# Two attention layers with conditioned normalization and SwiGLU over 16 batch entries

A Trainium2 kernel in raw Bass, and a series of changes to it. Each change is traced through the code, then its result is given.

The kernel pipelines 32 work items, 16 batch entries through two layers, over steps -3 to 33; `stages(s)` says which layer's item is in which stage, and each step has eight slots. Every engine runs its own queue, the four compute engines with the same slot loop: the tensor engine does projections, scores, value sums and transposes, the scalar engine exponentials and evacuations, the vector engine maxima and splits, Pool low parts and Newton steps, and the sync queue the DMAs. Two PSUM work banks are shared by all small uses: `bank_uses` lists them in order, `k % 2` picks the bank, and `work_full` and `work_free` count fills and releases. Exponentiated scores pass through the 8-slot ring `E`, guarded by `s2_full`, `exp_done` and `pv_done`. Other buffers are ordered by counting semaphores, most of whose targets follow from the item number.

## The inputs

The reference program's inputs, by name, type and shape:

~~~text
x: float32 [16, 256, 256]
cond_256: float32 [16, 64]
mask_SxS_bk1: bool [256, 256]
L0_cond_Wq: float32 [256, 256]
L0_cond_Wk: float32 [256, 256]
L0_cond_Wv: float32 [256, 256]
L0_cond_Wo: float32 [256, 256]
L0_cond_g1w: float32 [256, 64]
L0_cond_g1b: float32 [256]
L0_cond_b1w: float32 [256, 64]
L0_cond_b1b: float32 [256]
L0_cond_g2w: float32 [256, 64]
L0_cond_g2b: float32 [256]
L0_cond_b2w: float32 [256, 64]
L0_cond_b2b: float32 [256]
L0_cond_gate_w: float32 [1024, 256]
L0_cond_hid_w: float32 [1024, 256]
L0_cond_out_w: float32 [256, 1024]
L1_cond_Wq: float32 [256, 256]
L1_cond_Wk: float32 [256, 256]
L1_cond_Wv: float32 [256, 256]
L1_cond_Wo: float32 [256, 256]
L1_cond_rms_scale: float32 [256]
L1_cond_Wc: float32 [512, 64]
L1_cond_bc: float32 [512]
~~~

## The kernel

This version passes the check below. Parts that the changes do not touch are left out, as marked.

~~~python
from contextlib import ExitStack
import concourse.bass as bass
from concourse import mybir
F32 = mybir.dt.float32
F32R = mybir.dt.float32r
BF16 = mybir.dt.bfloat16
I32 = mybir.dt.int32
U8 = mybir.dt.uint8
ACT = mybir.ActivationFunctionType
ALU = mybir.AluOpType
AX_X = mybir.AxisListType.X
P = 128
B = 16
T = 256
D = 256
H = 16
DH = D // H
HID = 1024
FC = D // P
TC = T // P
HC = HID // P
DT = 64
EPS = 1e-6
SCORE_SCALE = DH ** -0.5
PARTS = 6 * DH
ROWS = PARTS + 3
SLOTS = 8
UNITS = 16
E_RING = 8
VW = 32
NEG = -1.0e38
CLAMP = 5.0e37
RSQRT_MAGIC = float(0x5F3759DF)
NEWTON_OPS = 12
BRANCH = B - 1
SHIFT_OPS = 4
FIRST, LAST = -3, 2 * B + 1
C_G1, C_B1, C_G2, C_B2, C_SHIFT, C_SCALE = 0, 2, 4, 6, 8, 10
CCH = 12
def stages(s):
    def layer(n):
        return None if n < 0 or n >= 2 * B else n // B
    at = {"N": s + 3, "A": s + 2, "V": s + 1, "B1": s + 1, "B2": s, "C": s - 1}
    found = {k: layer(n) for k, n in at.items()}
    found["C2"] = 0 if layer(s - 2) == 0 else None
    found["C3"] = 0 if layer(s - 3) == 0 else None
    found["R"] = 1 if layer(s - 2) == 1 else None
    return found
def q_slot(L, later=0):
    return None if L["A"] is None else 1 - L["A"] + later
def bank_uses(L):
    uses = []
    for g in range(SLOTS):
        if g == 0 and L["A"] == 1:
            uses.append("Q")
        if g == 0 and L["B2"] is not None:
            uses.append("sh1")
        if g == 1 and L["C"] is not None:
            uses += ["T1a", "T1b"]
        if g == 1 and L["A"] == 0:
            uses.append("Q")
        if g == 2 and L["C"] is not None:
            uses.append("T2")
        if g == 3 and L["C"] is not None:
            uses.append("Wo")
        if g == q_slot(L, 1):
            uses.append("K")
        if g == 1 and L["R"] is not None:
            uses.append("bcR")
        if g == 3 and L["V"] is not None:
            uses.append("V")
        if g == 5:
            uses += ["ms"] * (L["N"] == 0 or L["C"] is not None) + ["sh0"] * (L["B1"] is not None)
        if L["C2"] is not None:
            uses.append(f"F{g}")
        if g == 6:
            uses += ["bcC"] * (L["C"] == 0) + ["bcN"] * (L["N"] == 0)
    return uses
USES_BEFORE = {FIRST: 0}
# ... lines 80 to 87 left out
    def n(self, ahead):
        return self.s + ahead
    def last(self):
        return Step(self.s0 - 1, self.turn, self.full)
    def bank(self, use):
        k = USES_BEFORE[self.s0] + bank_uses(self.L).index(use)
        before = k // 2
        if self.turn is not None:
            per = (USES_BEFORE[self.s0 + 2] - USES_BEFORE[self.s0]) // 2
            before = self.turn * per + before
        return k % 2, before
def key_halves(layer, full):
    return (1,) if layer == 1 and not full else (0, 1)
def after(eng, sem, count):
    if isinstance(count, int) and count <= 0:
        return
    eng.wait_ge(sem, count)
# ... lines 105 to 127 left out
def build(nc, xT, w0, w_ffn, w_out, w1, condT, cond_w, cond_b, rms_scale, mask, maskT, yT):
    ctx = ExitStack()
    with ctx:
        def sb(name, shape, dt):
            return ctx.enter_context(nc.sbuf_tensor(name, shape, dt))
        def pb(name):
            return ctx.enter_context(nc.psum_tensor(name, [P, 512], F32))
        def sem(name):
            return ctx.enter_context(nc.semaphore(name))
        X = sb("X", [P, B, FC, T], F32)
# ... lines 138 to 147 left out
        E = sb("E", [P, E_RING, 2 * T], F32)
# ... lines 149 to 196 left out
        scr = [nc.dram_tensor(f"scr{i}", (2, 6 * DH, 8 * T), BF16, kind="Internal").ap() for i in range(2)]
        m_scr = [nc.dram_tensor(f"m_scr{i}", (24, T), BF16, kind="Internal").ap() for i in range(2)]
# ... lines 199 to 246 left out
        RAW = [
# ... lines 248 to 256 left out
        SWAPS = {(13, 4): 0, (13, 6): 1, (14, 4): 2, (16, 4): 3}
        def flat(ap):
            return ap.rearrange("p a b -> p (a b)")
        block = ctx.enter_context(nc.Block())
        @block.sync
        def _(sp):
# ... lines 263 to 266 left out
            for i, (src, _, _) in enumerate(RAW):
# ... lines 268 to 271 left out
                if i == 1:
# ... lines 273 to 275 left out
                    sp.dma_start(rest[0:DT, :, :].rearrange("p a b -> p (a b)"), cond_w[:, 512:1024]).then_inc(small_loaded, 16)
                    sp.dma_start(crm[0:DT, :, :].rearrange("p a b -> p (a b)"), cond_w[:, 1024:1536]).then_inc(small_loaded, 16)
                    sp.dma_start(hf[:, 0, 0:P].bitcast(I32).rearrange("p (c t) -> p c t", c=TC), mask).then_inc(small_loaded, 16)
                    sp.dma_start(hf[:, 1, 0:P].bitcast(I32).rearrange("p (c t) -> p c t", c=TC), maskT).then_inc(small_loaded, 16)
            def write_parts(par, row, parts, written):
                for c in range(FC):
                    dst = bass.AP(scr[par].tensor, (6 * DH * c + row) * 8 * T,
                                  [[T, P], [DH * 8 * T, 3], [1, T]])
                    sp.dma_start(dst, parts[:, :, c, :]).then_inc(written, 16)
            def read_stack(par, half_):
                row = 0
                for parts in (3, 2, 1):
                    k = DH * parts
                    src = bass.AP(scr[par].tensor, half_ * 6 * DH * 8 * T,
                                  [[8 * T, k], [(6 * DH - k) * 8 * T, 2], [1, 8 * T]])
                    dst = stack[par][row:row + k, :, 8 * half_:8 * half_ + 8, :]
                    sp.dma_start(dst.rearrange("r o h t -> r o (h t)"), src).then_inc(stack_loaded[half_], 16)
                    row += k
            def store_result(n, made):
                after(sp, out_ready, made)
                sp.dma_start(yT[:, :, bass.ds(n * T, T)].rearrange("c p t -> p c t"), crm[:, :, :])\
                  .then_inc(out_stored, 16)
            def step(st):
# ... lines 299 to 315 left out
                rows_made = [None, None]
                for half_, stage in enumerate(("B1", "B2")):
                    if L[stage] is not None:
                        b, k = st.bank(f"sh{half_}")
                        rows_made[half_] = (work_free[b], held(k + 1))
                result_made = held(st.n(-2 - B) + 1)
                def rows_out(half_):
                    after(sp, shift_loaded[half_], rows_read[half_])
                    after(sp, *rows_made[half_])
                    sp.dma_start(m_scr[half_], nT[:, :]).then_inc(shift_written, 16)
                def rows_in(half_):
                    after(sp, s2_full, rows_used[half_])
                    after(sp, shift_written, rows_written[half_])
                    sp.dma_start(qst[par if half_ else 1 - par][PARTS:ROWS, 8 * half_:8 * half_ + 8, :],
                                 m_scr[half_].rearrange("(r h) t -> r h t", r=3)).then_inc(shift_loaded[half_], 16)
                def load_swap(slot):
                    m = SWAPS.get((st.s0, slot))
                    if m is not None:
                        after(sp, swap_lo, m)
                        if m == 0:
                            sp.wait_ge(n_lo, B)
                            sp.wait_ge(n_hi, B)
                        sp.dma_start(nrm[:, :, :], w1[m].rearrange("(c p) n -> p c n", p=P)).then_inc(swap_loaded, 16)
                if L["N"] == 0 and st.s0 > FIRST:
                    after(sp, x_loaded, x_before)
                    load_x(n_x)
                load_swap(4)
                if L["B2"] is not None:
                    rows_out(1)
                    rows_in(1)
                if L["A"] is not None:
                    for half_ in range(2):
                        after(sp, stack_loaded[half_], scratch_read)
                    after(sp, q_low, a_split)
                    write_parts(par, 0, qp, q_written)
                    after(sp, k_low, a_split)
                    write_parts(par, 3 * DH, kp, k_written)
                    after(sp, q_written, a_written)
                    after(sp, k_written, a_written)
                    if L["B2"] is not None:
                        after(sp, s2_full, heads_used[0])
                    read_stack(par, 0)
                load_swap(6)
                if L["R"] is not None:
                    store_result(st.n(-2 - B), result_made)
                if L["B1"] is not None:
                    rows_out(0)
                    rows_in(0)
                if L["A"] is not None:
                    if L["B2"] is not None:
                        after(sp, s2_full, heads_used[1])
                    read_stack(par, 1)
                for r in registers:
                    nc.sync.free_register(r)
            run_steps(nc.sync, step)
            sp.wait_ge(out_stored, 16 * B)
        @block.tensor
        def _(pe):
            mm = nc.tensor.matmul
            def mm3(out, lh, ll, rh, rl, first, last):
# ... lines 376 to 380 left out
            for c in range(CCH):
                src = (y, rest, crm)[c // 4][0:DT, :, :].rearrange("p a b -> p (a b)")
                last = mm(acc[:, B * c:B * (c + 1)], src[:, P * (c % 4):P * (c % 4 + 1)],
                          cT[:, 0 if c < 8 else 1, :], start=True, stop=True)
# ... lines 385 to 390 left out
            def open_bank(st, use):
                b, k = st.bank(use)
                after(pe, work_free[b], k)
                return work[b], work_full[b]
            def project_T(out, w, xh, xl, chunks=FC):
                for m in range(FC):
# ... lines 397 to 401 left out
            def scores_for_max(st, g):
                n, par = st.n(1), 1 - st.par
                if g in (0, 4):
                    after(pe, stack_loaded[g // 4], 48 * (n + 1))
                if not st.full:
                    both = g == 0 and st.s0 == BRANCH
                    after(pe, s1_free, UNITS * n + 2 * g - (1 if both else 2))
                    bank = s1ps[g % 2]
                    for qh in range(TC):
                        out = bank[:, T * qh:T * (qh + 1)]
                        mm(out.rearrange("p (h t) -> p h t", h=2), identb[:, :],
                           msk[:, qh, P:T][:, None, :].to_broadcast([P, 2, P]),
                           start=True, stop=False, skip_group_check=True)
                        for i in range(2):
                            h = 2 * g + i
                            last = mm(out[:, P * i:P * (i + 1)], qst[par][0:PARTS, h, P * qh:P * (qh + 1)],
                                      kst[par][0:PARTS, h, P:T], start=False, stop=True,
                                      skip_group_check=True)
                    last.then_inc(s1_full, 2)
                    return
                for qh in range(TC):
                    u = 2 * g + qh
                    after(pe, s1_free, UNITS * n + u - 1)
                    bank = s1ps[u % 2]
                    if st.L["B1"] == 1:
                        mm(bank[:, :].rearrange("p (h t) -> p h t", h=2), identb[:, :],
                           msk[:, qh, :][:, None, :].to_broadcast([P, 2, T]),
                           start=True, stop=False, skip_group_check=True)
                    for i in range(2):
                        h = 2 * g + i
                        last = mm(bank[:, T * i:T * (i + 1)], qst[par][0:PARTS, h, P * qh:P * (qh + 1)],
                                  kst[par][0:PARTS, h, :], start=st.L["B1"] == 0, stop=True,
                                  skip_group_check=True)
                    last.then_inc(s1_full, 1)
            def scores(st, g):
                n, par = st.n(0), st.par
                if g in (0, 4):
                    after(pe, shift_loaded[g // 4], 16 * (n + 1))
                short = st.L["B2"] == 1 and not st.full
                for kh in key_halves(st.L["B2"], st.full):
                    u = 2 * g + kh
                    both = g == 0 and st.s0 == BRANCH + 1
                    after(pe, exp_done, UNITS * n + (2 * g - 2 if short and not both else 2 * g + kh - 1 - both))
                    bank = s2ps[g % 2 if short else u % 2]
                    if st.L["B2"] == 1:
                        mm(bank[:, :].rearrange("p (h t) -> p h t", h=2), identb[:, :],
                           mskT[:, kh, :][:, None, :].to_broadcast([P, 2, T]),
                           start=True, stop=False, skip_group_check=True)
                    for i in range(2):
                        h = 2 * g + i
                        last = mm(bank[:, T * i:T * (i + 1)], kst[par][0:ROWS, h, P * kh:P * (kh + 1)],
                                  qst[par][0:ROWS, h, :], start=st.L["B2"] == 0, stop=True,
                                  skip_group_check=True)
                    last.then_inc(s2_full, 2 if short else 1)
            def values(st, j):
                n, layer = (st.n(-1), st.L["C"]) if j == 3 else (st.n(0), st.L["B2"])
                halves = key_halves(layer, st.full)
                v_of = vaug[st.par if j < 3 else 1 - st.par]
                after(pe, exp_done, UNITS * n + 4 * j + 4)
                if j % 2 == 0:
                    after(pe, oT_ready, 2 * n + j // 2)
                for kh in halves:
                    for i in range(4):
                        h = 4 * j + i
                        u = 2 * (h // 2) + kh
                        last = mm(pvps[32 * i:32 * (i + 1), T * (j % 2):T * (j % 2 + 1)],
                                  v_of[:, kh, h, :], E[:, u % E_RING, T * (h % 2):T * (h % 2 + 1)],
                                  start=kh == halves[0], stop=kh == TC - 1, skip_group_check=True)
                last.then_inc(pv_done, 1)
# ... lines 471 to 519 left out
            def output_projection(st):
                b, k = st.bank("T2")
                after(pe, work_free[b], k + 1)
                bank, full = open_bank(st, "Wo")
                project_T(bank, 3, oh, ol).then_inc(full, 1)
            def qk_projection(st, use, w):
                after(pe, n_lo, st.n(2) + 1)
                bank, full = open_bank(st, use)
                project_T(bank, w, xnh[st.par], xnl[st.par]).then_inc(full, 1)
            def mean_squares(st):
                bank, full = open_bank(st, "ms")
                jobs = []
                if st.L["N"] == 0:
                    after(pe, sq_n, st.n(3) + 1)
                    jobs.append((nrm[:, :, :], 0))
                if st.L["C"] is not None:
                    after(pe, sq_c, st.n(-1) + 1)
# ... lines 537 to 548 left out
            def shift_transpose(st, half_):
                bank, full = open_bank(st, f"sh{half_}")
                after(pe, shift_parts, 2 * st.n(1 - half_) + half_ + 1)
                out = bank[0:24, 0:P].bitcast(BF16)
                for qh in range(TC):
                    last = nc.tensor.transpose(out[:, P * qh:P * (qh + 1)],
                                               nparts[:, qh, :, :].rearrange("p r h -> p (r h)"), identb[:, :])
                last.then_inc(full, 1)
            def query_projection(st):
                if st.s0 + 2 == B:
                    pe.wait_ge(swap_lo, 2)
                qk_projection(st, "Q", 0)
            def step(st):
                L = st.L
# ... lines 563 to 566 left out
                for g in range(SLOTS):
# ... lines 568 to 571 left out
                            divide_out(st)
                        if g == 3:
                            if st.s0 - 1 == B:
                                pe.wait_ge(swap_lo, 4)
                            output_projection(st)
                    if g == 5:
                        if L["N"] == 0 or L["C"] is not None:
                            mean_squares(st)
                        if L["B1"] is not None:
                            shift_transpose(st, 0)
                    if g == 0 and L["A"] == 1:
                        query_projection(st)
                    if g == 0 and L["C"] is not None:
                        values(st, 3)
                    if L["B1"] is not None:
                        scores_for_max(st, g)
                    if L["B2"] is not None:
                        if g == 0:
                            shift_transpose(st, 1)
                        scores(st, g)
                        if g in (2, 4, 6):
                            values(st, g // 2 - 1)
                    if g == 1 and L["A"] == 0:
                        query_projection(st)
                    if g == q_slot(L, 1):
                        qk_projection(st, "K", 1)
                    if g == 1 and L["R"] is not None:
                        broadcast_rstd(st, "bcR", 2)
                    if g == 3 and L["V"] is not None:
                        if st.s0 + 1 == B:
                            pe.wait_ge(swap_lo, 3)
                        value_projection(st)
                    if L["C2"] is not None:
                        swiglu_up(st, g)
                        if g >= 2:
# ... lines 607 to 609 left out
                    if g == 6:
                        if L["C"] == 0:
                            broadcast_rstd(st, "bcC", 2)
                        if L["N"] == 0:
                            broadcast_rstd(st, "bcN", 0)
            def short():
                pe.wait_ge(flag_ready, 1)
# ... lines 617 to 619 left out
        def _(dve):
# ... lines 621 to 623 left out
            for i, (_, hi, lo) in enumerate(RAW):
                dve.wait_ge(raw_loaded[i % 2], 16 * (i // 2 + 1))
                dve.wait_ge(raw_hi, i + 1)
                v.tensor_tensor(lo, flat(raw[i % 2]), hi.bitcast(F32), ALU.subtract).then_inc(raw_lo, 1)
                if i == 0:
                    dve.wait_ge(cond_tanh, 1)
# ... lines 630 to 650 left out
            def maxima(st, g):
                n = st.n(1)
                if not st.full:
                    after(dve, s1_full, UNITS * n + 2 * g + 2)
                    v.tensor_reduce(nmax[:, g // 4, :, 2 * (g % 4):2 * (g % 4) + 2],
                                    s1ps[g % 2][:, :].rearrange("p (q h t) -> p q h t", q=2, h=2), AX_X,
                                    ALU.max, negate=True).then_inc(s1_free, 2)
                    return
                for qh in range(TC):
                    u = 2 * g + qh
                    after(dve, s1_full, UNITS * n + u + 1)
                    v.tensor_reduce(nmax[:, g // 4, qh, 2 * (g % 4):2 * (g % 4) + 2],
                                    s1ps[u % 2][:, :].rearrange("p (h t) -> p h t", h=2), AX_X, ALU.max,
                                    negate=True).then_inc(s1_free, 1)
            def shift_split(st, half_):
                n = st.n(1)
                k = 2 * n + half_
                done = SHIFT_OPS * k
                nm = nmax[:, half_, :, :]
                after(dve, s1_free, UNITS * n + 8 * half_ + 8)
                v.tensor_scalar(nm, nm, CLAMP, None, ALU.min).then_inc(shift_order, 1)
                after(dve, shift_order, done + 1)
                if half_ or st.L["B2"] is not None:
                    b, k = st.bank("sh0" if half_ else "sh1")
                    after(dve, work_full[b], k + 1)
                v.tensor_copy(nparts[:, :, 0, :], nm).then_inc(shift_order, 1)
                after(dve, shift_order, done + 2)
                v.tensor_tensor(nrest[:, :, :], nm, nparts[:, :, 0, :], ALU.subtract).then_inc(shift_order, 1)
                after(dve, shift_order, done + 3)
                v.tensor_copy(nparts[:, :, 1, :], nrest[:, :, :]).then_inc(shift_order, 1)
                after(dve, shift_order, done + 4)
                v.tensor_tensor(nparts[:, :, 2, :], nrest[:, :, :], nparts[:, :, 1, :],
                                ALU.subtract).then_inc(shift_parts, 1)
            def opened(st, use):
                b, k = st.bank(use)
                after(dve, work_full[b], k + 1)
                return work[b], work_free[b]
# ... lines 688 to 696 left out
            def o_split(st):
                bank, free = opened(st, "T2")
                after(dve, o_high, st.n(-1) + 1)
                v.tensor_tensor(flat(ol[:, :, :]), bank[:, :], flat(oh[:, :, :]).bitcast(F32), ALU.subtract)\
                 .then_inc(free, 1)
            def qk_split(st, use, parts, hi_at, high, mid, low):
                n = st.n(2)
                bank, free = opened(st, use)
                after(dve, high, n + 1)
                after(dve, k_low if use == "Q" else q_low, n if use == "Q" else n + 1)
                v.tensor_tensor(flat(rest[:, :, :]), bank[:, :],
                                parts[:, hi_at, :, :].rearrange("p c t -> p (c t)"), ALU.subtract).then_inc(free, 1)
                b, k = st.bank(use)
                after(dve, work_free[b], k + 1)
                v.tensor_copy(parts[:, 1, :, :], rest[:, :, :]).then_inc(mid, 1)
# ... lines 712 to 718 left out
            def rsqrt(st):
                lo = 0 if st.L["N"] == 0 else 2
                hi = 4 if st.L["C"] is not None else 2
                c = slice(lo, hi)
                bank, free = opened(st, "ms")
                v.tensor_scalar(half_var[:, c], bank[:, c], EPS, -0.5, ALU.add, ALU.mult).then_inc(guess_order, 1)
                v.tensor_scalar(var[:, c], bank[:, c], EPS, None, ALU.add).then_inc(free, 1)
                b, k = st.bank("ms")
                after(dve, work_free[b], k + 1)
                v.tensor_scalar(half[:, c].bitcast(I32), var[:, c].bitcast(I32), 1, None,
                                ALU.logical_shift_right).then_inc(guess_order, 1)
# ... lines 730 to 740 left out
            def normalize(st, use, dst, src):
                bank, free = opened(st, use)
                v.tensor_tensor(dst, src, bank[:, 0:T][:, None, :].to_broadcast([P, FC, T]), ALU.mult)\
                 .then_inc(free, 1)
            def swiglu(st, i):
                n = st.n(-2)
                bank, free = opened(st, f"F{i}")
                after(dve, tanh_ready, HC * n + i + 1)
                v.scalar_tensor_tensor(th[:, i % 2, :], th[:, i % 2, :], 1.0, bank[:, 0:T],
# ... lines 750 to 754 left out
            def step(st):
                L = st.L
                for g in range(SLOTS):
                    if g == 1 and L["C"] is not None:
                        divide(st)
                    if g == 2:
                        if L["C3"] is not None:
                            n = st.n(-3)
                            after(dve, down_done, HC * (n + 1))
                            x_n = X[:, bass.ds(n, 1), :, :].rearrange("p o c t -> p (o c t)")
                            v.tensor_tensor(x_n, acc[:, :], x_n, ALU.add).then_inc(x1_ready, 1)
                        if L["C"] is not None:
                            o_split(st)
                    if g == 3 and L["C"] == 0:
                        attention_residual(st)
                    if g == 5 and (L["N"] == 0 or L["C"] is not None):
                        rsqrt(st)
                    if g == 7:
                        if L["C"] == 0:
                            normalize(st, "bcC", crm[:, :, :], y[:, :, :])
                        if L["N"] == 0:
                            n = st.n(3)
                            normalize(st, "bcN", nrm[:, :, :],
                                      X[:, bass.ds(n, 1), :, :].rearrange("p o c t -> p (o c) t"))
                    if g == 0 and L["A"] == 1:
                        qk_split(st, "Q", qp, 0, q_high, q_mid, q_low)
                    if L["B1"] is not None:
                        maxima(st, g)
                        if g == 4:
                            shift_split(st, 0)
                        if g == 7:
                            shift_split(st, 1)
                    if g == 1 and L["A"] == 0:
                        qk_split(st, "Q", qp, 0, q_high, q_mid, q_low)
                    if g == q_slot(L, 1):
                        qk_split(st, "K", kp, 2, k_high, k_mid, k_low)
                    if g == 1 and L["R"] is not None:
                        after(dve, out_stored, 16 * (st.n(-2) - B))
                        normalize(st, "bcR", crm[:, :, :], y[:, :, :])
                    if (g == 7 and L["C"] == 1) or (g == 6 and (L["N"] == 0 or L["C"] == 0)):
                        diagonals(st)
                    if L["C2"] is not None:
                        swiglu(st, g)
                    m = SWAPS.get((st.s0, g))
                    if m is not None:
                        dve.wait_ge(swap_hi, m + 1)
                        v.tensor_tensor(Wl[:, m, :, :], nrm[:, :, :], Wh[:, m, :, :].bitcast(F32),
                                        ALU.subtract).then_inc(swap_lo, 1)
            def short():
                dve.wait_ge(flag_ready, 1)
# ... lines 805 to 807 left out
        def _(act):
            a = nc.scalar
            for i, (_, hi, lo) in enumerate(RAW):
                act.wait_ge(raw_loaded[i % 2], 16 * (i // 2 + 1))
                a.copy(hi, flat(raw[i % 2])).then_inc(raw_hi, 1)
                if i == 0:
                    act.wait_ge(small_loaded, 16 * 8)
                    a.activation(cth[:, :], cT[:, 0, :], ACT.Tanh, scale=0.5).then_inc(cond_tanh, 1)
            act.wait_ge(cond_ready, 2)
            def opened(st, use):
                b, k = st.bank(use)
                after(act, work_full[b], k + 1)
                return work[b], work_free[b]
            def exps(st, g):
                n = st.n(0)
                short = st.L["B2"] == 1 and not st.full
                for kh in key_halves(st.L["B2"], st.full):
                    u = 2 * g + kh
                    after(act, s2_full, UNITS * n + u + 1)
                    after(act, pv_done, 4 * n + u // 4 - 1)
                    a.activation(E[:, u % E_RING, :], s2ps[g % 2 if short else u % 2][:, :], ACT.Exp,
                                 scale=SCORE_SCALE).then_inc(exp_done, 2 if short else 1)
            def store_oT(st, pair):
                n = st.n(-pair)
                after(act, pv_done, 4 * n + 2 * pair + 2)
                if pair == 0 and st.L["C"] is not None:
                    for use in ("T1a", "T1b"):
                        b, k = st.bank(use)
                        after(act, work_full[b], k + 1)
                a.copy(oT[:, 2 * pair:2 * pair + 2, :], pvps[:, :].rearrange("p (j t) -> p j t", j=2))\
                 .then_inc(oT_ready, 1)
            def tanh(st, i):
                bank, _ = opened(st, f"F{i}")
                if i >= 2:
                    b, k = st.bank(f"F{i - 2}")
                    after(act, work_free[b], k + 1)
                a.activation(th[:, i % 2, :], bank[:, 0:T], ACT.Tanh, scale=0.5).then_inc(tanh_ready, 1)
            def h_high_part(st, n, i):
                b, k = st.bank(f"F{i}")
                after(act, work_free[b], k + 1)
                after(act, down_done, HC * n + i - 1)
                a.copy(hh[:, i % 2, :], hf[:, i % 2, :]).then_inc(h_high, 1)
            def affine(st, buf, gain, shift, b, done, count):
                for c in range(FC):
                    a.activation(buf[:, c, :], buf[:, c, :], ACT.Identity,
                                 scale=cond[:, gain + c, bass.ds(b, 1)],
                                 bias=cond[:, shift + c, bass.ds(b, 1)]).then_inc(done, 1)
                after(act, done, count)
            def shift_store(st, half_):
                bank, free = opened(st, f"sh{half_}")
                after(act, shift_written, 16 * (2 * st.n(1 - half_) + half_))
                a.copy(nT[:, :], bank[0:24, 0:P].bitcast(BF16)).then_inc(free, 1)
            def query_high(st):
                bank, _ = opened(st, "Q")
                after(act, q_written, 32 * st.n(2))
                a.copy(qp[:, 0, :, :].rearrange("p c t -> p (c t)"), bank[:, :]).then_inc(q_high, 1)
            def step(st):
                L = st.L
                for g in range(SLOTS):
                    if g == 0 and L["C3"] is not None:
                        h_high_part(st.last(), st.n(-3), HC - 1)
                    if g == 2 and L["C"] is not None:
                        bank, _ = opened(st, "T2")
                        a.copy(flat(oh[:, :, :]), bank[:, :]).then_inc(o_high, 1)
                    if g == 3 and L["C"] == 1:
                        bank, free = opened(st, "Wo")
                        if L["R"] is not None:
                            b, k = st.bank("bcR")
                            after(act, work_free[b], k + 1)
                        else:
                            act.wait_ge(z_ready, B)
                        a.copy(flat(y[:, :, :]), bank[:, :]).then_inc(free, 1)
                    if g == 0 and L["A"] == 1:
                        query_high(st)
                    if g == 0 and L["C"] is not None:
                        store_oT(st, 1)
                    if L["B2"] is not None:
                        exps(st, g)
                        if g == 0:
                            shift_store(st, 1)
                        if g == 5:
                            store_oT(st, 0)
                    if g == 5 and L["B1"] is not None:
                        shift_store(st, 0)
                    if g == 1 and L["A"] == 0:
                        query_high(st)
                    if g == q_slot(L, 1):
                        bank, _ = opened(st, "K")
                        after(act, k_written, 32 * st.n(2))
                        a.copy(kp[:, 2, :, :].rearrange("p c t -> p (c t)"), bank[:, :]).then_inc(k_high, 1)
                    if g == 2 and L["R"] is not None:
                        n = st.n(-2)
                        b, k = st.bank("bcR")
                        after(act, work_free[b], k + 1)
                        affine(st, crm, C_SCALE, C_SHIFT, n - B, c_affine, 2 * (n + 1))
                    if g == 3 and L["V"] is not None:
                        bank, free = opened(st, "V")
                        after(act, pv_done, 4 * st.n(0))
                        a.copy(vaug[1 - st.par][:, :, :, 0:DH],
                               bank[:, :].rearrange("p (t h d) -> p t h d", t=TC, h=H)).then_inc(free, 1)
                    if g == 4 and L["N"] == 1:
                        n = st.n(3)
                        after(act, x1_ready, n - B + 1)
                        a.copy(xnh[1 - st.par][:, :, :],
                               X[:, bass.ds(n - B, 1), :, :].rearrange("p o c t -> p (o c) t")).then_inc(n_hi, 1)
                    if g == 7 and L["C"] == 0:
                        n = st.n(-1)
                        b, k = st.bank("bcC")
                        after(act, work_free[b], k + 1)
                        affine(st, crm, C_G2, C_B2, n, c_affine, 2 * (n + 1))
                        a.copy(xch[1 - st.par][:, :, :], crm[:, :, :]).then_inc(c_hi, 1)
                    if L["C2"] is not None:
                        tanh(st, g)
                        if g >= 1:
                            h_high_part(st, st.n(-2), g - 1)
                    if g == 7 and L["N"] == 0:
                        n = st.n(3)
                        b, k = st.bank("bcN")
                        after(act, work_free[b], k + 1)
                        affine(st, nrm, C_G1, C_B1, n, n_affine, 2 * (n + 1))
                        a.copy(xnh[1 - st.par][:, :, :], nrm[:, :, :]).then_inc(n_hi, 1)
                    m = SWAPS.get((st.s0, g))
                    if m is not None:
                        act.wait_ge(swap_loaded, 16 * (m + 1))
                        b, k = st.bank(("K", "K", "V", "Wo")[m])
                        act.wait_ge(work_full[b], k + 1)
                        a.copy(Wh[:, m, :, :], nrm[:, :, :]).then_inc(swap_hi, 1)
            def short():
                act.wait_ge(flag_ready, 1)
                return nc.scalar.value_load(short_flag[0:1, 0:1], min_val=0, max_val=1)
            run_steps(nc.scalar, step, short)
        @block.gpsimd
        def _(pool):
# ... lines 941 to 947 left out
            last.then_inc(consts, 1)
            pool.wait_ge(consts, 2)
            p.affine_select(out=ident[:, :], in_=ident[:, :], compare_op=ALU.not_equal, fill=1.0, base=0,
                            pattern=[[-1, P]], channel_multiplier=1).then_inc(consts, 1)
            pool.wait_ge(consts, 3)
            p.tensor_copy(identb[:, :], ident[:, :]).then_inc(consts, 1)
            for i in range(2):
                last = p.memset(vaug[i][:, :, :, DH:DH + 1], 1.0)
            last.then_inc(consts, 1)
            def xb(n):
                return X[:, bass.ds(n, 1), :, :].rearrange("p o c t -> p (o c) t")
            def low_q(st, parts, hi_at, lo_at, mid, low):
                n = st.n(2)
                after(pool, mid, n + 1)
                p.tensor_tensor(parts[:, lo_at, :, :], rest[:, :, :], parts[:, 1, :, :],
                                ALU.subtract).then_inc(low, 1)
            def newton_steps(st):
                done = NEWTON_OPS * st.n(3)
                c = slice(0 if st.L["N"] == 0 else 2, 4 if st.L["C"] is not None else 2)
                r, t = rstd[:, c], tmp4[:, c]
                after(pool, guess_ready, st.n(3) + 1)
                for i in range(3):
                    after(pool, newton, done + 4 * i)
                    p.tensor_tensor(t, r, r, ALU.mult).then_inc(newton, 1)
                    after(pool, newton, done + 4 * i + 1)
                    p.tensor_tensor(t, t, half_var[:, c], ALU.mult).then_inc(newton, 1)
                    after(pool, newton, done + 4 * i + 2)
                    p.tensor_tensor(t, t, three_halves[:, c], ALU.add).then_inc(newton, 1)
                    after(pool, newton, done + 4 * i + 3)
                    p.tensor_tensor(r, r, t, ALU.mult).then_inc(newton, 1)
            def step(st):
                L = st.L
                for g in range(SLOTS):
                    if g == 0 and L["C3"] is not None:
                        h_low_part(st.n(-3), HC - 1)
                    if g == q_slot(L):
                        low_q(st, qp, 0, 2, q_mid, q_low)
                    if g == 2:
                        if L["N"] == 0:
                            n = st.n(3)
                            after(pool, x_loaded, 16 * (n + 1))
                            after(pool, n_lo, n)
                            p.tensor_tensor(nrm[:, :, :], xb(n), xb(n), ALU.mult).then_inc(sq_n, 1)
                    if g == q_slot(L, 1):
                        low_q(st, kp, 2, 0, k_mid, k_low)
                    if g == 2 and L["R"] is not None:
                        n = st.n(-2)
                        after(pool, c_affine, 2 * (n + 1))
                        p.tensor_tensor(crm[:, :, :], crm[:, :, :], xb(n - B), ALU.add).then_inc(out_ready, 1)
                    if g == 3 and L["C"] is not None:
                        b, k = st.bank("Wo")
                        after(pool, work_free[b], k + 1)
                        b, k = st.bank("bcR") if L["R"] is not None else \
                            st.last().bank("bcN" if st.last().L["N"] == 0 else "bcC")
                        after(pool, work_full[b], k + 1)
                        p.tensor_tensor(dg[:, :, :].rearrange("p (c u) t -> p c (u t)", c=FC),
                                        y[:, :, :], y[:, :, :], ALU.mult).then_inc(sq_c, 1)
                    if g == 4 and L["N"] == 1:
                        n = st.n(3)
                        after(pool, n_hi, n + 1)
                        if L["V"] is not None:
                            b, k = st.bank("V")
                            after(pool, work_full[b], k + 1)
                        p.tensor_tensor(xnl[1 - st.par][:, :, :], xb(n - B),
                                        xnh[1 - st.par][:, :, :].bitcast(F32), ALU.subtract).then_inc(n_lo, 1)
                    if g == 5:
                        if L["N"] == 0 or L["C"] is not None:
                            newton_steps(st)
                        if L["C"] == 0:
                            n = st.n(-1)
                            p.tensor_tensor(xb(n), xb(n), y[:, :, :], ALU.add).then_inc(z_ready, 1)
                    if L["C2"] is not None and g >= 1:
                        h_low_part(st.n(-2), g - 1)
                if L["C"] == 0:
                    after(pool, c_hi, st.n(-1) + 1)
                    p.tensor_tensor(xcl[1 - st.par][:, :, :], crm[:, :, :],
                                    xch[1 - st.par][:, :, :].bitcast(F32), ALU.subtract).then_inc(c_lo, 1)
                if L["N"] == 0:
                    after(pool, n_hi, st.n(3) + 1)
                    p.tensor_tensor(xnl[1 - st.par][:, :, :], nrm[:, :, :],
                                    xnh[1 - st.par][:, :, :].bitcast(F32), ALU.subtract).then_inc(n_lo, 1)
            def h_low_part(n, i):
                after(pool, h_high, HC * n + i + 1)
                after(pool, down_done, HC * n + i - 1)
                p.tensor_tensor(hl[:, i % 2, :], hf[:, i % 2, :], hh[:, i % 2, :].bitcast(F32),
                                ALU.subtract).then_inc(h_low, 1)
            run_steps(nc.gpsimd, step)
def kernel(**inputs):
# ... lines 1036 to 1039 left out
    def t(name):
        return a[name].T
# ... lines 1042 to 1064 left out
    args = [nc.dram_tensor(k, v.shape, mybir.dt.from_np(v.dtype), kind="ExternalInput").ap()
            for k, v in arrays.items()]
    args.append(nc.dram_tensor("yT", (FC, P, B * T), F32, kind="ExternalOutput").ap())
# ... lines 1068 to 1072 left out
~~~

## The check

Each version is built for the chip and then run in the instruction-level simulator with its race detector on. The run must end, and the outputs must be finite and agree with the reference within bounds. A version can fail by a data race (a PSUM bank conflict among them), a semaphore race, a deadlock, NaN or inf, wrong values, a read of memory that it has not written, or a refusal by the build. The simulator fills memory that was never written with NaN and refuses most reads of bytes that still belong to an earlier tile.

## Change 1, to the kernel above

~~~diff
--- before.py
+++ after.py
@@ -910,22 +910,23 @@
                         after(act, x1_ready, n - B + 1)
                         a.copy(xnh[1 - st.par][:, :, :],
                                X[:, bass.ds(n - B, 1), :, :].rearrange("p o c t -> p (o c) t")).then_inc(n_hi, 1)
-                    if g == 7 and L["C"] == 0:
-                        n = st.n(-1)
-                        b, k = st.bank("bcC")
-                        after(act, work_free[b], k + 1)
-                        affine(st, crm, C_G2, C_B2, n, c_affine, 2 * (n + 1))
-                        a.copy(xch[1 - st.par][:, :, :], crm[:, :, :]).then_inc(c_hi, 1)
+                    if g == 7:
+                        if L["C"] == 0:
+                            n = st.n(-1)
+                            b, k = st.bank("bcC")
+                            after(act, work_free[b], k + 1)
+                            affine(st, crm, C_G2, C_B2, n, c_affine, 2 * (n + 1))
+                            a.copy(xch[1 - st.par][:, :, :], crm[:, :, :]).then_inc(c_hi, 1)
+                        if L["N"] == 0:
+                            n = st.n(3)
+                            b, k = st.bank("bcN")
+                            after(act, work_free[b], k + 1)
+                            affine(st, nrm, C_G1, C_B1, n, n_affine, 2 * (n + 1))
+                            a.copy(xnh[1 - st.par][:, :, :], nrm[:, :, :]).then_inc(n_hi, 1)
                     if L["C2"] is not None:
                         tanh(st, g)
                         if g >= 1:
                             h_high_part(st, st.n(-2), g - 1)
-                    if g == 7 and L["N"] == 0:
-                        n = st.n(3)
-                        b, k = st.bank("bcN")
-                        after(act, work_free[b], k + 1)
-                        affine(st, nrm, C_G1, C_B1, n, n_affine, 2 * (n + 1))
-                        a.copy(xnh[1 - st.par][:, :, :], nrm[:, :, :]).then_inc(n_hi, 1)
                     m = SWAPS.get((st.s0, g))
                     if m is not None:
                         act.wait_ge(swap_loaded, 16 * (m + 1))
~~~

On the scalar engine's queue, slot 7's `bcN` block (`affine` on `nrm`, the copy into `xnh`) moves ahead of `tanh(st, 7)` and `h_high_part(st, st.n(-2), 6)`. Two things are to be checked: whether the `work_free` count awaited for `bcN` can be reached without the two calls now queued behind it, and whether the F7 bank, `th` and `hf` stay ordered with the later `tanh_ready` and `h_high`.

The `bcN` count is raised by `normalize(st, "bcN", ...)`, which the vector engine issues in slot 7 ahead of `swiglu(st, 7)`. The tensor engine fills that bank in slot 6, before F7 in slot 7. `tanh(st, 7)` waits for F7's `work_full`, and `h_high_part(st, st.n(-2), 6)` follows it on the scalar queue, so in the passing kernel both already run only after `bcN` is filled. Before the normalize, the vector queue needs `tanh_ready` only up to `HC * n + 7`, from `tanh(st, 6)`, still ahead. The `bcN` wait needs neither displaced call.

`tanh(st, 7)` keeps its waits for F7 and for F5's `work_free`, from the previous user of `th[:, 1, :]`. `swiglu(st, 7)` keeps its wait for `HC * n + 8`. `h_high_part` keeps F6's `work_free` and `down_done` at `HC * n + 5`. The moved block increments only `n_affine` and `n_hi` and touches `nrm`, `cond` and `xnh`, so both counts name the same instructions and the buffers stay ordered.

Verdict: it passes the check.

Result: the version passed the check.

## Change 2, on top of change 1

~~~diff
--- before.py
+++ after.py
@@ -350,17 +350,19 @@
                     write_parts(par, 0, qp, q_written)
                     after(sp, k_low, a_split)
                     write_parts(par, 3 * DH, kp, k_written)
+                if L["B1"] is not None:
+                    rows_out(0)
+                if L["A"] is not None:
                     after(sp, q_written, a_written)
                     after(sp, k_written, a_written)
                     if L["B2"] is not None:
                         after(sp, s2_full, heads_used[0])
                     read_stack(par, 0)
                 load_swap(6)
+                if L["B1"] is not None:
+                    rows_in(0)
                 if L["R"] is not None:
                     store_result(st.n(-2 - B), result_made)
-                if L["B1"] is not None:
-                    rows_out(0)
-                    rows_in(0)
                 if L["A"] is not None:
                     if L["B2"] is not None:
                         after(sp, s2_full, heads_used[1])
@@ -581,8 +583,6 @@
                             shift_transpose(st, 0)
                     if g == 0 and L["A"] == 1:
                         query_projection(st)
-                    if g == 0 and L["C"] is not None:
-                        values(st, 3)
                     if L["B1"] is not None:
                         scores_for_max(st, g)
                     if L["B2"] is not None:
@@ -591,6 +591,8 @@
                         scores(st, g)
                         if g in (2, 4, 6):
                             values(st, g // 2 - 1)
+                    if g == 0 and L["C"] is not None:
+                        values(st, 3)
                     if g == 1 and L["A"] == 0:
                         query_projection(st)
                     if g == q_slot(L, 1):
@@ -776,15 +778,13 @@
                             n = st.n(3)
                             normalize(st, "bcN", nrm[:, :, :],
                                       X[:, bass.ds(n, 1), :, :].rearrange("p o c t -> p (o c) t"))
-                    if g == 0 and L["A"] == 1:
-                        qk_split(st, "Q", qp, 0, q_high, q_mid, q_low)
                     if L["B1"] is not None:
                         maxima(st, g)
                         if g == 4:
                             shift_split(st, 0)
                         if g == 7:
                             shift_split(st, 1)
-                    if g == 1 and L["A"] == 0:
+                    if g == q_slot(L):
                         qk_split(st, "Q", qp, 0, q_high, q_mid, q_low)
                     if g == q_slot(L, 1):
                         qk_split(st, "K", kp, 2, k_high, k_mid, k_low)
@@ -857,10 +857,6 @@
                 bank, free = opened(st, f"sh{half_}")
                 after(act, shift_written, 16 * (2 * st.n(1 - half_) + half_))
                 a.copy(nT[:, :], bank[0:24, 0:P].bitcast(BF16)).then_inc(free, 1)
-            def query_high(st):
-                bank, _ = opened(st, "Q")
-                after(act, q_written, 32 * st.n(2))
-                a.copy(qp[:, 0, :, :].rearrange("p c t -> p (c t)"), bank[:, :]).then_inc(q_high, 1)
             def step(st):
                 L = st.L
                 for g in range(SLOTS):
@@ -877,20 +873,20 @@
                         else:
                             act.wait_ge(z_ready, B)
                         a.copy(flat(y[:, :, :]), bank[:, :]).then_inc(free, 1)
-                    if g == 0 and L["A"] == 1:
-                        query_high(st)
-                    if g == 0 and L["C"] is not None:
-                        store_oT(st, 1)
                     if L["B2"] is not None:
                         exps(st, g)
                         if g == 0:
                             shift_store(st, 1)
                         if g == 5:
                             store_oT(st, 0)
+                    if g == 0 and L["C"] is not None:
+                        store_oT(st, 1)
                     if g == 5 and L["B1"] is not None:
                         shift_store(st, 0)
-                    if g == 1 and L["A"] == 0:
-                        query_high(st)
+                    if g == q_slot(L):
+                        bank, _ = opened(st, "Q")
+                        after(act, q_written, 32 * st.n(2))
+                        a.copy(qp[:, 0, :, :].rearrange("p c t -> p (c t)"), bank[:, :]).then_inc(q_high, 1)
                     if g == q_slot(L, 1):
                         bank, _ = opened(st, "K")
                         after(act, k_written, 32 * st.n(2))
@@ -1003,20 +999,20 @@
                         after(pool, work_full[b], k + 1)
                         p.tensor_tensor(dg[:, :, :].rearrange("p (c u) t -> p c (u t)", c=FC),
                                         y[:, :, :], y[:, :, :], ALU.mult).then_inc(sq_c, 1)
-                    if g == 4 and L["N"] == 1:
-                        n = st.n(3)
-                        after(pool, n_hi, n + 1)
-                        if L["V"] is not None:
-                            b, k = st.bank("V")
-                            after(pool, work_full[b], k + 1)
-                        p.tensor_tensor(xnl[1 - st.par][:, :, :], xb(n - B),
-                                        xnh[1 - st.par][:, :, :].bitcast(F32), ALU.subtract).then_inc(n_lo, 1)
                     if g == 5:
                         if L["N"] == 0 or L["C"] is not None:
                             newton_steps(st)
                         if L["C"] == 0:
                             n = st.n(-1)
                             p.tensor_tensor(xb(n), xb(n), y[:, :, :], ALU.add).then_inc(z_ready, 1)
+                        if L["N"] == 1:
+                            n = st.n(3)
+                            after(pool, n_hi, n + 1)
+                            if L["V"] is not None:
+                                b, k = st.bank("V")
+                                after(pool, work_full[b], k + 1)
+                            p.tensor_tensor(xnl[1 - st.par][:, :, :], xb(n - B),
+                                            xnh[1 - st.par][:, :, :].bitcast(F32), ALU.subtract).then_inc(n_lo, 1)
                     if L["C2"] is not None and g >= 1:
                         h_low_part(st.n(-2), g - 1)
                 if L["C"] == 0:
~~~

The change reorders sync's `rows_out(0)`, `rows_in(0)` and `store_result`, places `values(st, 3)`, `store_oT(st, 1)` and the layer-1 Q evacuation after slot 0's score work, and moves Pool's layer-1 `xnl` subtraction to slot 5. Two things are to be checked: whether every wait in the new orders can be met by work not queued behind it, and whether `exps` overwrites `E` slots only after `values` has read them.

`rows_out(0)` waits for `sh0`'s `work_free`, from `shift_store(st, 0)` in scalar slot 5. Behind it now stand `read_stack(par, 0)`, whose `stack_loaded[0]` the tensor engine awaits in slot 0 of the next step, and `load_swap(6)`, whose `swap_loaded` the scalar engine awaits in slot 6 of step 13. `store_result`, now behind `rows_in(0)`, is awaited through `out_stored` one step later. In slot 0 the tensor order is Q, `scores_for_max`, `sh1`, `scores`, `values(st, 3)`; the scalar order is `exps`, `shift_store(st, 1)`, `store_oT(st, 1)`, Q, and `maxima(st, 0)` needs only `scores_for_max`. The banks of Q and `sh1` are reopened after all five. Pool's subtraction feeds `n_lo`, awaited by the next step's `qk_projection`. Each wait is met by earlier work.

Unit u lands in `E[:, u % E_RING, :]`, 8 slots. `values(st, 3)` reads units 12 to 15 of the previous item, slots 4 to 7. `exps` for g = 0 and 1 writes slots 0 to 3 under `pv_done` at 4n - 1, reached by `values` for j = 2 a step earlier. Unit 4 waits for 4n, raised by `values(st, 3)` itself, ahead of `scores(st, 2)`. Every overwrite follows its read.

Verdict: it passes the check.

Result: the version passed the check.

## Change 3, on top of change 2

~~~diff
--- before.py
+++ after.py
@@ -51,7 +51,7 @@
 def bank_uses(L):
     uses = []
     for g in range(SLOTS):
-        if g == 0 and L["A"] == 1:
+        if g == q_slot(L):
             uses.append("Q")
         if g == 0 and L["B2"] is not None:
             uses.append("sh1")
~~~

In `bank_uses`, the condition of the first `"Q"` append becomes `g == q_slot(L)`, and the later append under `g == 1 and L["A"] == 0` stays. Two things are to be checked: whether each listed entry matches exactly one `open_bank` and one `work_free` increment, and whether the position of `"Q"` relative to `"T1a"` and `"T1b"` matches the order in which the tensor engine opens banks.

For `L["A"] == 0`, `q_slot(L)` is 1, so at g = 1 both appends fire. Step -2 is the first such step; its list is "Q", "Q", "K", "ms", "bcN", five entries. The tensor engine opens Q once, and `index(use)` always returns the first "Q", so the second entry takes a number that nothing opens or frees. Step -3 listed "ms" and "bcN", numbers 0 and 1, one release in each bank. In step -2 Q is number 2, the unused entry 3, K 4 and "ms" 5, which gives bank 1 with `before` = 2.

`open_bank(st, "ms")` waits for `work_free[1]` at 2, but only the `bcN` of step -3 has released bank 1. The tensor engine stops there. `rsqrt` waits for `work_full[1]` at 3, and the scalar engine's slot 7 waits for the release of `bcN`, whose fill is queued behind "ms".

The new list also puts "Q" ahead of "T1a" and "T1b". Those two need `L["C"]`, first set at s = 1, so this second mismatch is never reached: step -2 already deadlocks.

Verdict: it deadlocks.

Result: the version deadlocked.

~~~text
DeadlockException: Deadlock detected!
simulate(): machine quiescent with 18 timeline(s) still parked — deadlock:
  core 0 I-1011: parked on SemWait { wait: SyncWait { sync_type: semaphore, id: 126, ant_name: Some("work_free1"), wait_mode: sem_ge_imm, wait_value: Some(2), wait_reg: None }, receive_overhead_ns: 12 }
  core 0 I-12470: parked on SemWait { wait: SyncWait { sync_type: semaphore, id: 125, ant_name: Some("work_free0"), wait_mode: sem_ge_imm, wait_value: Some(4), wait_reg: None }, receive_overhead_ns: 8 }
  core 0 I-12471: parked on DeviceAcquire { device: Engine { engine: Activation, component: WAIT_STAGE }, role: OTHER, parts: DeviceParts { mask: 65535, mode: 0 } }
  core 0 I-12473: parked on DeviceAcquire { device: Engine { engine: Activation, component: WAIT_STAGE }, role: OTHER, parts: DeviceParts { mask: 65535, mode: 0 } }
[cut]
~~~

## Change 4, on top of change 2

~~~diff
--- before.py
+++ after.py
@@ -999,20 +999,20 @@
                         after(pool, work_full[b], k + 1)
                         p.tensor_tensor(dg[:, :, :].rearrange("p (c u) t -> p c (u t)", c=FC),
                                         y[:, :, :], y[:, :, :], ALU.mult).then_inc(sq_c, 1)
+                    if g == 4 and L["N"] == 1:
+                        n = st.n(3)
+                        after(pool, n_hi, n + 1)
+                        if L["V"] is not None:
+                            b, k = st.bank("V")
+                            after(pool, work_full[b], k + 1)
+                        p.tensor_tensor(xnl[1 - st.par][:, :, :], xb(n - B),
+                                        xnh[1 - st.par][:, :, :].bitcast(F32), ALU.subtract).then_inc(n_lo, 1)
                     if g == 5:
                         if L["N"] == 0 or L["C"] is not None:
                             newton_steps(st)
                         if L["C"] == 0:
                             n = st.n(-1)
                             p.tensor_tensor(xb(n), xb(n), y[:, :, :], ALU.add).then_inc(z_ready, 1)
-                        if L["N"] == 1:
-                            n = st.n(3)
-                            after(pool, n_hi, n + 1)
-                            if L["V"] is not None:
-                                b, k = st.bank("V")
-                                after(pool, work_full[b], k + 1)
-                            p.tensor_tensor(xnl[1 - st.par][:, :, :], xb(n - B),
-                                            xnh[1 - st.par][:, :, :].bitcast(F32), ALU.subtract).then_inc(n_lo, 1)
                     if L["C2"] is not None and g >= 1:
                         h_low_part(st.n(-2), g - 1)
                 if L["C"] == 0:
~~~

The change moves Pool's layer-1 `xnl` subtraction from slot 5, after `newton_steps`, to slot 4, ahead of it. Two things are to be checked: whether the `n_hi` and V `work_full` counts awaited there can be reached without `newton_steps` or other Pool work queued behind them, and whether every earlier read of `xnl[1 - st.par]` has finished before the write at the new place.

`n_hi` comes from the scalar engine's slot-4 copy into `xnh`. On that queue `tanh(st, 4)` and `h_high_part(..., 3)` stand behind the copy, so Pool's `h_low_part(..., 3)`, now behind the subtraction, already depended on what follows the copy. V's `work_full` comes from tensor slot 3. `newton_steps` belongs to `rsqrt` on "ms", which the tensor engine opens in slot 5, after V. The `z_ready` add for item 15 is in step 16, and the scalar engine awaits `B` of them in step 17. Both counts are reached without Pool's later work.

`qk_projection` reads `xnl[st.par]`, so `xnl[1 - st.par]` was read by Q and K in the previous step, and V's guard covers its own read in slot 3. `L["N"] == 1` spans s = 13 to 28, where V is always active, so the wait on "V" is always issued. The Trainium skill's page "TensorE: Matmul & The Clock Gate" states that matmuls complete in program order, so V's increment also covers the earlier Q and K matmuls. The next readers wait for `n_lo` at `st.n(2) + 1`. The write falls between its readers.

Verdict: it passes the check.

Result: the version passed the check.
